# A change to a kernel

A Trainium2 kernel in raw Bass. Each change is traced through the code before it is run; then its result is given, and at the end why.

## The inputs

From the reference program:

~~~python
kernel_name = 'mk_early_fusion_d1_tok_img768_r4_a693d9'
~~~

The reference program's inputs, by name, type and shape:

~~~text
x: float32 [64, 12, 224, 224]
txt: float32 [64, 32, 192]
L0_tok_channel_weights: float32 [12, 192]
L0_attn_norm_scale: float32 [192]
L0_attn_norm_bias: float32 [192]
L0_attn_W_attn: float32 [192, 576]
L0_attn_b_attn: float32 [576]
L0_attn_W_proj: float32 [192, 192]
L0_attn_b_proj: float32 [192]
L0_attn_sinks: float32 [12]
L0_attn_rezero: float32 [1]
L0_ffn_gate_w: float32 [8, 192]
L0_ffn_w13: float32 [8, 1024, 192]
L0_ffn_w2: float32 [8, 192, 512]
L0_ffn_norm_w: float32 [8, 192]
~~~

## The kernel

This version passes the check below. Parts that the changes do not touch are left out, as marked.

~~~python
import math
from contextlib import ExitStack
import numpy as np
import concourse.bass as bass
from concourse import mybir
IMG, PATCH, CH = 224, 16, 12
SIDE = IMG // PATCH
HALF = PATCH // 2
GRP = 4
NG = CH // GRP
XP = GRP * SIDE * 2
XF = HALF * IMG
D = 192
HEADS, HD = 12, 16
PAIRS = HEADS // 2
TXT = 32
T = SIDE * SIDE + TXT
TT = T // 2
IMG1 = SIDE * SIDE - TT
C = D // 2
C1 = C + 1
E, TOPK, HID = 8, 2, 512
NEG = -1e30
FAR = 1 << 20
RW = 204
COL_W, COL_ID = D, D + E
LN_EPS, RMS_EPS = 1e-5, 1e-6
SUB = 4
ROWS = TT * SUB
def capacity(tokens):
    return int(math.ceil(1.25 * TOPK * tokens / E))
# ... lines 32 to 58 left out
    filler = np.zeros((TT, 2, 2, RW), np.uint32)
    for par in range(2):
# ... lines 61 to 77 left out
CONST_NAMES = ["cos", "sin", "ident", "mask_q0", "mask_q1", "mask_k", "sel", "split", "small",
               "before", "patch", "filler"]
class Batch:
    def __init__(self, half, par, lag=0):
        self.par = (par - lag) % 2
        self.half = half + (par - lag) // 2
        self.b = 2 * half + (par - lag)
    def ago(self, n):
        return Batch(self.half, self.par, n)
def wait(eng, sem, value):
    if not (isinstance(value, int) and value <= 0):
        eng.wait_ge(sem, value)
def hold(eng, sem, value, held):
    if not (isinstance(value, int) and value <= 0):
        eng.wait_ge(sem, value)
        eng.sem_inc(held, 1)
def build(nc, x, txt, chan_w, norm_scale, norm_bias, w_attn, b_attn, w_proj, b_proj, sinks,
          rezero, gate_t, w13_t, w2_t, norm_w_t, const, out):
    fp32, fp32r, bf16 = mybir.dt.float32, mybir.dt.float32r, mybir.dt.bfloat16
    u32 = mybir.dt.uint32
    ALU, ACT, AX = mybir.AluOpType, mybir.ActivationFunctionType, mybir.AxisListType
    B = x.shape[0]
    TOKENS = B * T
    CAP = capacity(TOKENS)
    SLOTS = E * CAP
    FILLS = CAP // T
    TILES = CAP // ROWS
    assert FILLS * T == CAP and TILES * ROWS == CAP and TILES % 2 == 0 and B % 2 == 0
    assert CAP % (2 * T) == 0
    moe_rows = nc.dram_tensor("moe_rows", [SLOTS + ROWS, RW], fp32).ap()
    ctx = ExitStack()
    with ctx:
        def sb(name, shape, dt=fp32):
            return ctx.enter_context(nc.sbuf_tensor(name, shape, dt))
        def sem(name):
            return ctx.enter_context(nc.semaphore(name))
        bank = [ctx.enter_context(nc.psum_tensor(f"bank{i}", [128, 512], fp32)) for i in range(8)]
# ... lines 115 to 125 left out
        before = sb("before", [TT, TT], bf16)
        ones = sb("ones", [TT, TT], bf16)
        patch = sb("patch", [XP, SIDE])
        filler = sb("filler", [TT, 2, 2, RW], u32)
# ... lines 130 to 197 left out
        taken = 0
        def view(parts, a, b):
            nonlocal taken
            taken += a * b
            assert taken <= 2 * NG * XF
            return arena[0:parts, taken - a * b:taken].rearrange("p (a b) -> p a b", a=a)
        w_raw = view(128, 2, 2 * HID)
        xr = [view(TT, SUB, RW) for _ in range(2)]
        z = view(TT, SUB, 256)
        act_g = view(128, 2, ROWS)
        hid = view(128, 4, ROWS)
        y = view(TT, SUB, D)
        ys = [view(TT, SUB, D) for _ in range(2)]
        nw = sb("nw", [128, 2])
        w_hi = [sb(f"w_hi{i}", [128, 2, 2 * HID], fp32r) for i in range(2)]
        w_lo = [sb(f"w_lo{i}", [128, 2, 2 * HID], fp32r) for i in range(2)]
        w_dn = [prob[:, 4 * D * i:4 * D * (i + 1)].rearrange("p (j n) -> p j n", j=4) for i in range(2)]
        sq = prob[0:TT, 8 * D:(8 + SUB) * D].rearrange("p (s n) -> p s n", s=SUB)
        ssum = sb("ssum", [TT, SUB])
        rms = sb("rms", [TT, SUB])
        rms2 = sb("rms2", [TT, SUB])
        za_hi = sb("za_hi", [128, ROWS], fp32r)
        za_lo = sb("za_lo", [128, ROWS], fp32r)
        zb_hi = sb("zb_hi", [128, ROWS], fp32r)
        zb = sb("zb", [128, ROWS], fp32r)
        w_slot = sb("w_slot", [TT, SUB])
        who = [sb(f"who{i}", [TT, SUB], u32) for i in range(2)]
        loaded = sem("loaded")
        staged = sem("staged")
        unstaged = sem("unstaged")
        cleared = sem("cleared")
        prepared = sem("prepared")
# ... lines 230 to 232 left out
        held = sem("held")
# ... lines 234 to 239 left out
        spare_set = sem("spare_set")
# ... lines 241 to 276 left out
        w_loaded = sem("w_loaded")
        w_rounded = sem("w_rounded")
        w_split = sem("w_split")
        rows_loaded = [sem(f"rows_loaded{i}") for i in range(2)]
        squared, rms_sum, rms_made, z_scaled, z_made = (sem(n) for n in ("squared", "rms_sum", "rms_made", "z_scaled", "z_made"))
        za_turned, zb_turned = sem("za_turned"), sem("zb_turned")
        za_rounded, zb_rounded = sem("za_rounded"), sem("zb_rounded")
        za_split, zb_split = sem("za_split"), sem("zb_split")
        gate_up = [sem(f"gate_up{j}") for j in range(4)]
        silued = sem("silued")
        hid_made = [sem(f"hid_made{j}") for j in range(4)]
        down = sem("down")
        y_added, y_weighted = sem("y_added"), sem("y_weighted")
        added = [sem(f"added{i}") for i in range(2)]
        N_SMALL = 21
        MASKS = 5
        def setup_sync(sp):
            for dst, src in (
                (cos[:, :, :], const["cos"]), (sin[:, :, :], const["sin"]), (ident[:, :], const["ident"]),
# ... lines 296 to 304 left out
            ):
                with nc.allow_non_contiguous_dma(reason="columns of a few vectors"):
                    sp.dma_start(dst, src).then_inc(loaded, 16)
            for g in range(NG):
                sp.dma_start(chan[:, g, :], chan_w[GRP * g:GRP * (g + 1), :].unsqueeze(1)
                             .to_broadcast([GRP, SIDE * 2, D])).then_inc(loaded, 16)
            sp.wait_ge(cleared, 1)
            sp.dma_start(w_out[0:C, :, :], w_proj.rearrange("(c p) n -> p c n", p=C)).then_inc(loaded, 16)
# ... lines 313 to 316 left out
            for n, (name, parts, width) in enumerate((("mask_q0", TT, 4 * TT), ("mask_q1", TT, 2 * T),
# ... lines 318 to 321 left out
                if len(src.shape) == 3:
                    src = src.rearrange("p a b -> p (a b)")
                sp.dma_start(staging[0:parts, 0:width], src).then_inc(staged, 16)
            sp.wait_ge(loaded, 16 * N_SMALL)
            sp.dma_start(out[TOKENS:TOKENS + ROWS, :].rearrange("(p s) n -> p s n", s=SUB),
                         filler[:, 0, 0, 0:D].bitcast(fp32).unsqueeze(1).to_broadcast([TT, SUB, D])
                         ).then_inc(spare_set, 16)
            sp.dma_start(moe_rows[SLOTS:SLOTS + ROWS, :].rearrange("(a p s) n -> p a (s n)", p=TT, s=2),
                         filler[:, 0:ROWS // T, :, :].bitcast(fp32).rearrange("p a s n -> p a (s n)")
                         ).then_inc(spare_set, 16)
            sp.wait_ge(folded, 1)
            sp.dma_start(w_qkv[C:C1, 1, :], b_fold[:, :]).then_inc(bias_placed, 16)
        x_img = x.rearrange("b (g c) (q r) w -> b (c q) g (r w)", g=NG, r=HALF)
        out_b = out[0:TOKENS, :].rearrange("(b t p) n -> b p t n", t=2, p=TT)
        rows_e = moe_rows[0:SLOTS, :].rearrange("(e f p s) n -> f p e (s n)", e=E, p=TT, s=2)
        def load_image(sp, at):
            wait(sp, x_pooled, NG * (at.b - 1))
            sp.dma_start(xin[at.par][:, :, :], x_img[at.b, :, :, :]).then_inc(x_loaded[at.par], 16)
        def load_text(sp, at):
            wait(sp, ln1_done, at.b - 1)
            wait(sp, h_kept, at.b - 1)
            sp.dma_start(h[at.par][IMG1:TT, 1, :], txt[at.b, :, :]).then_inc(txt_loaded[at.par], 16)
        def fill_slots(sp, at):
            wait(sp, filled[at.par], 16 * at.half)
            sp.dma_start(rows_e[at.b, :, :, :],
                         filler[:, at.par, :, :].bitcast(fp32).rearrange("p s n -> p (s n)")
                         .unsqueeze(1).to_broadcast([TT, E, 2 * RW])).then_inc(filled[at.par], 16)
        def store_h2(sp, at):
            sp.wait_ge(h2_made, at.b + 1)
            sp.dma_start(out_b[at.b, :, :, :], h2[at.par][:, :, :]).then_inc(h2_stored[at.par], 16)
        def setup_vector(dve):
            n = 0
            def done(ins):
                nonlocal n
                n += 1
                ins.then_inc(step0, 1)
            nc.vector.memset(sink_key[:, :], 0.0)
            nc.vector.memset(minus_half[:, :], -0.5)
            nc.vector.memset(w_out[:, :, :], 0.0).then_inc(cleared, 1)
            for tile in (w_qkv[C:C1, :, :], k_t[:, :, :, :].bitcast(fp32), q_t[:, :, :].bitcast(fp32),
                         shift[:, :, :], seen[:, :], val[0][:, :, :, :], val[1][:, :, :, :], row[0][:, :, :],
                         row[1][:, :, :]):
                nc.vector.memset(tile, 0.0)
            done(nc.vector.memset(ones[:, :], 1.0))
            dve.wait_ge(step0, n)
            for tile in (xn[:, :, :, C:C1], yn[:, :, :, C:C1], shift[:, :, 2 * HEADS:2 * HEADS + 2],
                         val[0][:, :, :, HD:HD + 1], val[1][:, :, :, HD:HD + 1]):
                nc.vector.memset(tile, 1.0)
            dve.wait_ge(loaded, 16 * N_SMALL)
            for k, (dst, parts, width) in enumerate((
                    (mask_q0[:, :, :], TT, 4 * TT), (mask_q1[:, :, :], TT, 2 * T), (mask_k[:, :, :], TT, 4 * TT),
                    (sel[:, :, :], 128, HEADS * (TT + 1)), (before[:, :], TT, TT))):
                dve.wait_ge(staged, 16 * (k + 1))
                src = staging[0:parts, 0:width]
                if len(dst.shape) == 3:
                    src = src.rearrange("p (a b) -> p a b", a=dst.shape[1])
                nc.vector.tensor_copy(dst, src).then_inc(unstaged, 1)
            nc.vector.tensor_copy(ident_r[:, :], ident[:, :])
            nc.vector.tensor_scalar(sink_tok[:, :], sink_tok[:, :], 4.0, None, ALU.mult)
            done(nc.vector.tensor_scalar(sink_ones[:, :], sink_key[:, :], 4.0, None, ALU.mult))
            nc.vector.tensor_copy(token[:, :], small[0:TT, 2 * E:2 * E + 2])
            dve.wait_ge(step0, n)
            done(nc.vector.tensor_copy(sink_hi[:, :], sink_ones[:, :]))
            dve.wait_ge(step0, n)
            done(nc.vector.scalar_tensor_tensor(out=sink_ones[:, :], in0=sink_hi[:, :].bitcast(fp32), scalar=split[:, 3:4],
                                                in1=sink_ones[:, :], op0=ALU.mult, op1=ALU.add))
            dve.wait_ge(step0, n)
            dve.wait_ge(unstaged, 4)
            sink_col = staging[:, 0:HEADS]
            dve.wait_ge(unstaged, 5)
            done(nc.vector.tensor_copy(sink_col, sel[:, :, TT:TT + 1].bitcast(fp32).rearrange("p a b -> p (a b)")))
            dve.wait_ge(step0, n)
            sink_at = sel[:, :, TT:TT + 1].rearrange("p a b -> p (a b)")
            done(nc.vector.tensor_tensor(sink_at, sink_ones[:, :], sink_col, ALU.add))
            dve.wait_ge(fold_done, 1)
            nc.vector.tensor_tensor(b_fold[:, 0:288], bank[0][0:1, 0:288], b_row[:, 0:288], ALU.add)
            nc.vector.tensor_tensor(b_fold[:, 288:576], bank[1][0:1, 0:288], b_row[:, 288:576],
                                    ALU.add).then_inc(folded, 1)
            for c in range(2):
                nc.vector.tensor_scalar(w_qkv[0:C, c, :], w_qkv[0:C, c, :], scale_col[:, c:c + 1], None, ALU.mult)
            nc.vector.tensor_scalar(w_out[:, :, :], w_out[:, :, :], rez[:, 0:1], None,
                                    ALU.mult).then_inc(prepared, 1)
            dve.wait_ge(prepared, 1)
            dve.wait_ge(step0, n)
        def setup_tensor(pe):
            pe.wait_ge(loaded, 16 * N_SMALL)
            for half in range(2):
                for c in range(2):
                    last = nc.tensor.matmul(bank[half][0:1, 0:288], bias_col[:, c:c + 1],
                                            w_qkv[0:C, c, 288 * half:288 * (half + 1)],
                                            start=(c == 0), stop=(c == 1))
            last.then_inc(fold_done, 1)
            pe.wait_ge(prepared, 1)
            pe.wait_ge(bias_placed, 16)
        TURNS = (0, 3, 1, 4, 2, 5)
        def pool_image(dve, at, g):
            if g == 0:
                dve.wait_ge(x_loaded[at.par], 16 * (at.half + 1))
                wait(dve, x_spread, at.b - 1)
            ins = nc.vector.tensor_reduce(
                pooled[at.par][:, g, :], xin[at.par][:, g, :].rearrange("p (r j c) -> p j r c", r=HALF, c=PATCH),
                AX.XY, ALU.add)
            ins.then_inc(x_pooled, 1)
        def norm1_stats(dve, at):
# ... lines 426 to 436 left out
            nc.vector.tensor_scalar(var1[:, :], mv1[:, :, 1:2].rearrange("p a b -> p (a b)"), LN_EPS, None,
                                    ALU.add).then_inc(ln1_step, 1)
        def norm1_apply(dve, at):
            n = at.b + 1
            dve.wait_ge(ln1_step, 4 * n)
            wait(dve, xn_turned, n - 1)
            for t in range(2):
                ins = nc.vector.tensor_scalar(xn[:, t, :, 0:C], h[at.par][:, t, :].rearrange("p (c k) -> p c k", c=2),
                                              mv1[:, t, 0:1], rstd1[:, t:t + 1], ALU.subtract, ALU.mult)
            ins.then_inc(ln1_done, 1)
        def rotate(dve, at, t):
            n = at.b + 1
            dve.wait_ge(qk_made[t], n)
            wait(dve, qk_rotated[t], 2 * at.b)
            src = bank[6 + t][0:TT, 0:2 * D]
            nc.vector.tensor_tensor(rot_c[:, t, :].rearrange("p (a k) -> p a k", k=8), src.rearrange("p (a k) -> p a k", k=8),
                                    cos[:, t, :].unsqueeze(1).to_broadcast([TT, 48, 8]), ALU.mult)
            nc.vector.tensor_tensor(rot_s[:, t, :].rearrange("p (a k) -> p a k", k=16), src.rearrange("p (a k) -> p a k", k=16),
                                    sin[:, t, :].unsqueeze(1).to_broadcast([TT, 24, 16]), ALU.mult).then_inc(qk_read[t], 1)
        def split_qk(dve, at, r):
            dve.wait_ge(qk_rounded, 6 * at.b + r + 1)
# ... lines 458 to 475 left out
        def max_scores(dve, at, k):
# ... lines 477 to 482 left out
            else:
                kk = k - 3
                dst, src = top[:, 1, 2 * kk:2 * kk + 2], bank[(k + 2) % 4][0:TT, 0:2 * T].rearrange("p (a n) -> p a n", a=2)
            nc.vector.tensor_reduce(dst, src, AX.X, ALU.max).then_inc(maxed[k], 1)
        def make_shift(dve, at):
            n = at.b + 1
# ... lines 489 to 496 left out
        def split_shift(dve, at):
            dve.wait_ge(shift_rounded, at.b + 1)
            nc.vector.scalar_tensor_tensor(out=shift_t[:, :], in0=shift_hi[:, :].bitcast(fp32), scalar=split[:, 2:3],
                                           in1=bank[5][:, 0:T], op0=ALU.mult, op1=ALU.add).then_inc(shift_ready, 1)
        def normalize(dve, at, t):
            n = at.b + 1
            dve.wait_ge(y_turned[t], n)
            src = bank[4 + t][0:TT, 0:3 * 128].rearrange("p (a k) -> p a k", k=32)
            nc.vector.reciprocal(rden[:, t, :], src[:, :, HD:HD + 1].rearrange("p a b -> p (a b)")).then_inc(den_ready, 1)
            dve.wait_ge(den_ready, 2 * at.b + t + 1)
            if t == 0:
# ... lines 508 to 512 left out
        def residual(dve, at):
            n = at.b + 1
            dve.wait_ge(projected, n)
            dve.wait_ge(h_kept, n)
            wait(dve, h2_stored[at.par], 16 * at.half)
            nc.vector.tensor_tensor(h2[at.par][:, :, :], bank[5][0:TT, 0:2 * D].rearrange("p (t n) -> p t n", t=2),
                                    h_keep[:, :, :], ALU.add).then_inc(h2_made, 1)
        def norm2_stats(dve, at):
            n = at.b + 1
# ... lines 522 to 530 left out
            nc.vector.tensor_scalar(var2[:, :], mv2[:, :, 1:2].rearrange("p a b -> p (a b)"), LN_EPS, None,
                                    ALU.add).then_inc(ln2_step, 1)
        def norm2_apply(dve, at):
            n = at.b + 1
            dve.wait_ge(ln2_step, 4 * n)
            wait(dve, scattered[at.par], 64 * at.half)
            for t in range(2):
                ins = nc.vector.tensor_scalar(row[at.par][:, t, 0:D], h2[at.par][:, t, :], mv2[:, t, 0:1], rstd2[:, t:t + 1],
                                              ALU.subtract, ALU.mult)
            ins.then_inc(ln2_done, 1)
        def choose(dve, at):
# ... lines 542 to 560 left out
            wait(dve, seen_counted, at.b)
            nc.vector.tensor_tensor(hot_sum[:, :, :], hot[:, :, 0, :], hot[:, :, 1, :], ALU.add).then_inc(hots_summed, 1)
        def weigh(dve, at):
            n = at.b + 1
# ... lines 565 to 602 left out
        def spread_patches(pool, at):
            wait(pool, h_summed, at.b)
            for g in range(NG):
                pool.wait_ge(x_pooled, NG * at.b + g + 1)
                ins = nc.gpsimd.tensor_tensor(spread[:, g, :].rearrange("p (i j) -> p i j", j=SIDE),
                                              pooled[at.par][:, g, :].unsqueeze(1).to_broadcast([XP, SIDE, SIDE]),
                                              patch[:, :].unsqueeze(2).to_broadcast([XP, SIDE, SIDE]), ALU.mult)
            ins.then_inc(x_spread, 1)
        def inverse_std(pool, at, var, rstd, ln_step):
            pool.wait_ge(ln_step, 4 * at.b + 3)
            nc.gpsimd.tensor_tensor(rstd[:, :], var[:, :], minus_half[:, 0:2], ALU.pow).then_inc(ln_step, 1)
# ... lines 614 to 624 left out
        def copy_h(act, at):
            n = at.b + 1
            act.wait_ge(h_summed, n)
            wait(act, ln1_done, at.b - 1)
            wait(act, h_kept, at.b - 1)
            nc.scalar.activation(h[at.par][:, 0, :], bank[6][0:TT, 0:D], ACT.Copy)
            nc.scalar.activation(h[at.par][0:IMG1, 1, :], bank[6][0:IMG1, D:2 * D], ACT.Copy).then_inc(h_copied, 1)
        def keep_h(act, at):
            act.wait_ge(h_copied, at.b + 1)
            act.wait_ge(txt_loaded[at.par], 16 * (at.half + 1))
            wait(act, h2_made, at.b)
            nc.scalar.activation(h_keep[:, :, :], h[at.par][:, :, :], ACT.Copy).then_inc(h_kept, 1)
        def copy_xn(act, at):
            act.wait_ge(xn_turned, at.b + 1)
            wait(act, v_made, at.b)
            nc.scalar.activation(xn_t[:, :, :], bank[7][0:C1, 0:2 * T].rearrange("p (c n) -> p c n", c=2),
                                 ACT.Copy).then_inc(xn_ready, 1)
        def copy_v(act, at):
            act.wait_ge(v_made, at.b + 1)
            wait(act, attended[2], at.b - 1)
            nc.scalar.activation(val[at.par][0:TT, :, :, 0:HD].rearrange("p t a k -> p (t a) k"),
                                 bank[6][0:TT, 0:2 * D].rearrange("p (a k) -> p a k", k=HD), ACT.Copy).then_inc(v_ready, 1)
        def round_qk(act, at, r):
            n = at.b + 1
            act.wait_ge(qk_turned[r], n)
            if r >= 2:
                act.wait_ge(qk_split[r - 2], n)
            else:
                wait(act, qk_split[r + 4], at.b)
            nc.scalar.activation(rounded[r % 2][:, :], bank[r % 4][:, 0:4 * TT], ACT.Copy).then_inc(qk_rounded, 1)
        def round_shift(act, at):
            act.wait_ge(shift_turned, at.b + 1)
            wait(act, shift_ready, at.b)
            nc.scalar.activation(shift_hi[:, :], bank[5][:, 0:T], ACT.Copy).then_inc(shift_rounded, 1)
# ... lines 659 to 671 left out
        def copy_y(act, at):
            act.wait_ge(attended[2], at.b + 1)
            wait(act, y_turned[1], at.b)
            nc.scalar.activation(y_t[:, 0:2, :], bank[4][:, 0:2 * T].rearrange("p (a n) -> p a n", a=2), ACT.Copy)
            nc.scalar.activation(y_t[:, 2, :], bank[5][:, 0:T], ACT.Copy).then_inc(y_copied, 1)
        def copy_yn(act, at):
            act.wait_ge(yn_turned, at.b + 1)
            wait(act, projected, at.b)
            nc.scalar.activation(yn_t[:, :, :], bank[4][0:C1, 0:2 * T].rearrange("p (c n) -> p c n", c=2),
                                 ACT.Copy).then_inc(yn_ready, 1)
        def copy_xf(act, at):
            act.wait_ge(xf_turned, at.b + 1)
            wait(act, gated, at.b)
            nc.scalar.activation(xf_t[:, :, :], bank[4][0:C, 0:2 * T].rearrange("p (c n) -> p c n", c=2),
                                 ACT.Copy).then_inc(xf_ready, 1)
        def exp_gap(act, at):
            act.wait_ge(gaps_made, at.b + 1)
            wait(act, weights_made, at.b)
            nc.scalar.activation(gexp[:, :], gap[:, :], ACT.Exp).then_inc(gate_exp, 1)
# ... lines 691 to 700 left out
        def turn_xn(pe, at):
            n = at.b + 1
            pe.wait_ge(ln1_done, n)
            wait(pe, qk_read[1], at.b)
            for c in range(2):
                for t in range(2):
                    ins = nc.tensor.transpose(bank[7][0:C1, T * c + TT * t:T * c + TT * (t + 1)], xn[:, t, c, :], ident[0:TT, 0:TT])
            ins.then_inc(xn_turned, 1)
        def make_qk(pe, at, t):
            n = at.b + 1
            pe.wait_ge(xn_ready, n)
            for c in range(2):
                ins = nc.tensor.matmul(bank[6 + t][0:TT, 0:2 * D], xn_t[:, c, TT * t:TT * (t + 1)], w_qkv[:, c, 0:2 * D],
                                       start=(c == 0), stop=(c == 1))
            ins.then_inc(qk_made[t], 1)
        def make_v(pe, at):
            n = at.b + 1
            pe.wait_ge(qk_read[0], n)
            for t in range(2):
                for c in range(2):
                    ins = nc.tensor.matmul(bank[6][0:TT, D * t:D * (t + 1)], xn_t[:, c, TT * t:TT * (t + 1)],
                                           w_qkv[:, c, 2 * D:3 * D], start=(c == 0), stop=(c == 1))
            ins.then_inc(v_made, 1)
# ... lines 724 to 762 left out
        def turn_shift(pe, at):
            n = at.b + 1
            pe.wait_ge(shift_made, n)
            wait(pe, h2_made, at.b)
            for t in range(2):
                ins = nc.tensor.transpose(bank[5][:, TT * t:TT * (t + 1)], shift[:, t, :], ident[0:TT, 0:TT])
            ins.then_inc(shift_turned, 1)
# ... lines 770 to 810 left out
        def after(at, n=1):
            return min(at.b + 1 + n, B) if isinstance(at.b, int) else at.b + 1 + n
        def turn_y(pe, at, t):
            n = at.b + 1
            if t == 0:
                pe.wait_ge(y_copied, n)
            for g in range(3):
                ins = nc.tensor.transpose(bank[4 + t][0:TT, 128 * g:128 * (g + 1)], y_t[:, g, TT * t:TT * (t + 1)], ident[:, :])
            ins.then_inc(y_turned[t], 1)
        def turn_yn(pe, at):
            n = at.b + 1
            pe.wait_ge(y_normed, 2 * n)
            for c in range(2):
                for t in range(2):
                    ins = nc.tensor.transpose(bank[4][0:C1, T * c + TT * t:T * c + TT * (t + 1)], yn[:, t, c, :], ident[0:TT, 0:TT])
            ins.then_inc(yn_turned, 1)
        def project(pe, at):
            n = at.b + 1
            pe.wait_ge(yn_ready, n)
            for t in range(2):
                for c in range(2):
                    ins = nc.tensor.matmul(bank[5][0:TT, D * t:D * (t + 1)], yn_t[:, c, TT * t:TT * (t + 1)], w_out[:, c, :],
                                           start=(c == 0), stop=(c == 1))
            ins.then_inc(projected, 1)
        def turn_xf(pe, at):
            n = at.b + 1
            pe.wait_ge(ln2_done, n)
            for c in range(2):
                for t in range(2):
                    ins = nc.tensor.transpose(bank[4][0:C, T * c + TT * t:T * c + TT * (t + 1)], row[at.par][:, t, C * c:C * (c + 1)],
                                              ident[0:TT, 0:TT])
            ins.then_inc(xf_turned, 1)
        def gate_logits(pe, at):
            n = at.b + 1
            pe.wait_ge(xf_ready, n)
            pe.wait_ge(shift_ready, after(at))
            for t in range(2):
                for c in range(2):
                    ins = nc.tensor.matmul(bank[5][0:TT, E * t:E * (t + 1)], xf_t[:, c, TT * t:TT * (t + 1)], gate[:, c, :],
                                           start=(c == 0), stop=(c == 1))
            ins.then_inc(gated, 1)
# ... lines 852 to 1004 left out
        PEEL = 6
        def steps(eng, step):
            def one(half, par, known):
                i = 2 * half + par if known else None
                step(eng, *(Batch(half, par, lag) if not known or 0 <= i - lag < B else None for lag in range(4)))
            for i in range(PEEL):
                one(i // 2, i % 2, True)
            with eng.Fori(PEEL // 2, B // 2) as half:
                one(half, 0, False)
                one(half, 1, False)
            for i in range(B, B + 3):
                one(i // 2, i % 2, True)
        def pass1_sync(sp):
            def one(half, par, fill, known=None):
                p, a, z = (Batch(half, par, lag) if known is None or 0 <= known - lag < B else None for lag in (0, 1, 3))
                if p:
                    load_image(sp, p)
                if a:
                    load_text(sp, a)
                if fill:
                    fill_slots(sp, p)
                if z:
                    store_h2(sp, z)
            for i in range(PEEL):
                one(i // 2, i % 2, i < FILLS, i)
            with sp.Fori(PEEL // 2, FILLS // 2) as half:
                one(half, 0, True)
                one(half, 1, True)
            with sp.Fori(FILLS // 2, B // 2) as half:
                one(half, 0, False)
                one(half, 1, False)
            for i in range(B, B + 3):
                one(i // 2, i % 2, False, i)
# ... lines 1038 to 1061 left out
        def scatter_waits(pool, z, fill):
            if fill or (fill is None and z.b < FILLS):
                pool.wait_ge(filled[z.par], 16 * (z.half + 1))
            else:
                pool.wait_ge(filled[z.par], 16 * (FILLS // 2))
            scatter_rows(pool, z)
        def scatter_rows(pool, at):
            pool.wait_ge(row_whole, at.b + 1)
            hold(pool, routed, at.b + 1, held)
            for t in range(2):
                for k in range(TOPK):
                    nc.gpsimd.indirect_dma_start(
                        out=moe_rows[0:SLOTS, :],
                        out_offset=bass.IndirectOffsetOnAxis(ap=slot[at.par][:, 2 * t + k:2 * t + k + 1], axis=0),
                        in_=row[at.par][:, t, :], in_offset=None, bounds_check=SLOTS - 1, oob_is_err=False,
                    ).then_inc(scattered[at.par], 16)
        rows_n = moe_rows.rearrange("(n p s) w -> n p s w", p=TT, s=SUB)
        def load_expert(sp, e):
            sp.wait_ge(w_split, e) if not isinstance(e, int) or e else None
            if not isinstance(e, int) or e:
                sp.wait_ge(down, TILES * (e - 1)) if not isinstance(e, int) or e > 1 else None
            for dst, src in ((w_raw[:, 0, :], w13_t[e, 0:128, :]), (w_raw[0:64, 1, :], w13_t[e, 128:D, :]),
                             (w_raw[64:128, 1, :], w13_t[e, 128:D, :]),
                             (nw[:, 0:1], norm_w_t[e, 0:128, :]), (nw[0:64, 1:2], norm_w_t[e, 128:D, :]),
                             (nw[64:128, 1:2], norm_w_t[e, 128:D, :])):
                sp.dma_start(dst, src).then_inc(w_loaded, 16)
        def load_down(sp, e, par):
            sp.dma_start(w_dn[par][:, :, :], w2_t[e, :, :].rearrange("(j p) n -> p j n", p=128)).then_inc(w_loaded, 16)
        def load_rows(sp, n, par, pair):
            wait(sp, y_weighted, n - 1)
            wait(sp, z_made, n - 1)
            sp.dma_start(xr[par][:, :, :], rows_n[n, :, :, :]).then_inc(rows_loaded[par], 16)
        def round_expert(act, e, par):
            act.wait_ge(w_loaded, 112 * (e + 1))
            wait(act, down, TILES * (e - 1))
            for c in range(2):
                ins = nc.scalar.activation(w_hi[par][:, c, :], w_raw[:, c, :], ACT.Copy, scale=nw[:, c:c + 1])
            ins.then_inc(w_rounded, 1)
        def split_expert(dve, e, par):
            dve.wait_ge(w_rounded, e + 1)
            for c in range(2):
                ins = nc.vector.scalar_tensor_tensor(out=w_lo[par][:, c, :], in0=w_raw[:, c, :], scalar=nw[:, c:c + 1],
                                                     in1=w_hi[par][:, c, :].bitcast(fp32), op0=ALU.mult, op1=ALU.subtract)
            ins.then_inc(w_split, 1)
        def square_rows(act, n, par, pair):
            act.wait_ge(rows_loaded[par], 16 * (pair + 1))
            wait(act, rms_sum, n)
            for s in range(SUB):
                ins = nc.scalar.activation(sq[:, s, :], xr[par][:, s, 0:D], ACT.Square, accum_out=ssum[:, s:s + 1])
            ins.then_inc(squared, 1)
        def make_z(dve, n, par):
            dve.wait_ge(squared, n + 1)
            nc.vector.tensor_scalar(rms[:, :], ssum[:, :], 1.0 / D, RMS_EPS / 4.0, ALU.mult, ALU.add).then_inc(rms_sum, 1)
            dve.wait_ge(rms_made, n + 1)
            wait(dve, zb_turned, n)
            for s in range(SUB):
                ins = nc.vector.tensor_scalar(z[:, s, 0:D], xr[par][:, s, 0:D], rms2[:, s:s + 1], None, ALU.mult)
            ins.then_inc(z_scaled, 1)
            dve.wait_ge(z_scaled, n + 1)
            nc.vector.tensor_copy(z[:, :, D:256], z[:, :, 128:D]).then_inc(z_made, 1)
        def turn_z(pe, n):
            pe.wait_ge(z_made, n + 1)
            wait(pe, za_split, n)
            wait(pe, zb_split, n)
            for s in range(SUB):
                ins = nc.tensor.transpose(bank[4][:, TT * s:TT * (s + 1)], z[:, s, 0:128], ident[0:TT, 0:TT])
            ins.then_inc(za_turned, 1)
            for s in range(SUB):
                ins = nc.tensor.transpose(bank[5][:, TT * s:TT * (s + 1)], z[:, s, 128:256], ident[0:TT, 0:TT])
            ins.then_inc(zb_turned, 1)
        def round_z(act, n):
            act.wait_ge(za_turned, n + 1)
            nc.scalar.activation(za_hi[:, :], bank[4][:, 0:ROWS], ACT.Copy).then_inc(za_rounded, 1)
            act.wait_ge(zb_turned, n + 1)
            nc.scalar.activation(zb_hi[:, :], bank[5][:, 0:ROWS], ACT.Copy).then_inc(zb_rounded, 1)
        def split_z(dve, n):
            dve.wait_ge(za_rounded, n + 1)
            nc.vector.tensor_tensor(za_lo[:, :], bank[4][:, 0:ROWS], za_hi[:, :].bitcast(fp32), ALU.subtract).then_inc(za_split, 1)
            dve.wait_ge(zb_rounded, n + 1)
            nc.vector.tensor_copy(zb[0:64, :], zb_hi[0:64, :].bitcast(fp32))
            nc.vector.tensor_tensor(zb[64:128, :], bank[5][64:128, 0:ROWS], zb_hi[64:128, :].bitcast(fp32),
                                    ALU.subtract).then_inc(zb_split, 1)
        def expert_up(pe, n, e_par, j):
            if j == 0:
                pe.wait_ge(za_split, n + 1)
# ... lines 1147 to 1160 left out
            ins.then_inc(gate_up[j], 1)
        def silu(act, n, j):
            act.wait_ge(gate_up[j], n + 1)
            if j >= 2:
                act.wait_ge(hid_made[j - 2], n + 1)
            else:
                wait(act, hid_made[j + 2], n)
            nc.scalar.activation(act_g[:, j % 2, :], bank[2 * (j % 2)][:, 0:ROWS], ACT.Silu).then_inc(silued, 1)
        def make_hid(dve, n, j):
            dve.wait_ge(silued, 4 * n + j + 1)
            if j == 0:
                wait(dve, down, n)
            nc.vector.tensor_tensor(hid[:, j, :], bank[2 * (j % 2) + 1][:, 0:ROWS], act_g[:, j % 2, :], ALU.mult).then_inc(hid_made[j], 1)
        def expert_down(pe, n, e_par):
            wait(pe, y_added, n)
            for j in range(4):
                pe.wait_ge(hid_made[j], n + 1)
                for s in range(SUB):
                    ins = nc.tensor.matmul(bank[6 + s // 2][0:TT, D * (s % 2):D * (s % 2 + 1)], hid[:, j, TT * s:TT * (s + 1)],
                                           w_dn[e_par][:, j, :], start=(j == 0 and s % 2 == 0), stop=(j == 3),
                                           skip_group_check=True)
            ins.then_inc(down, 1)
        def weigh_rows(dve, n, par, pair, e):
            dve.wait_ge(down, n + 1)
            wait(dve, added[par], 16 * SUB * pair)
            for s in range(0, SUB, 2):
                ins = nc.vector.tensor_tensor(y[:, s:s + 2, :], bank[6 + s // 2][0:TT, 0:2 * D].rearrange("p (s n) -> p s n", s=2),
                                              xr[par][:, s:s + 2, 0:D], ALU.add)
            nc.vector.tensor_copy(w_slot[:, :].unsqueeze(2), xr[par][:, :, bass.ds(COL_W + e, 1)])
            nc.vector.tensor_copy(who[par][:, :].unsqueeze(2), xr[par][:, :, COL_ID:COL_ID + 1].bitcast(u32)).then_inc(y_added, 1)
            dve.wait_ge(y_added, n + 1)
            for s in range(SUB):
                ins = nc.vector.tensor_scalar(ys[par][:, s, :], y[:, s, :], w_slot[:, s:s + 1], None, ALU.mult)
            ins.then_inc(y_weighted, 1)
        def inverse_rms(pool, n):
            pool.wait_ge(rms_sum, n + 1)
            nc.gpsimd.tensor_tensor(rms2[:, :], rms[:, :], minus_half[:, 0:SUB], ALU.pow).then_inc(rms_made, 1)
        def add_rows(pool, n, par, pair):
            pool.wait_ge(y_weighted, n + 1)
            if par:
                hold(pool, added[0], 16 * SUB * (pair + 1), held)
            else:
                hold(pool, added[1], 16 * SUB * pair, held)
            for s in range(SUB):
                nc.gpsimd.indirect_dma_start(
                    out=out[:, :], out_offset=bass.IndirectOffsetOnAxis(ap=who[par][:, s:s + 1], axis=0),
                    in_=ys[par][:, s, :], in_offset=None, bounds_check=TOKENS + ROWS - 1, oob_is_err=True,
                    compute_op=ALU.add).then_inc(added[par], 16)
        PT = TILES // 2
        def over_tiles(eng, tile, between=None):
            def expert(e, e_par):
                def pair_of(k):
                    pair = e * PT + k
                    for par in range(2):
                        tile(2 * pair + par, e, e_par, par, pair)
                pair_of(0)
                if between:
                    between(e + 1, 1 - e_par)
                with eng.Fori(1, PT) as k:
                    pair_of(k)
            expert(0, 0)
            expert(1, 1)
            with eng.Fori(1, E // 2) as e2:
                expert(2 * e2, 0)
                expert(2 * e2 + 1, 1)
        def ahead(n, par, pair):
            return n + 1, 1 - par, pair + par
        block = ctx.enter_context(nc.Block())
        @block.sync
        def _(sp):
            setup_sync(sp)
            pass1_sync(sp)
            sp.wait_ge(x_pooled, NG * B)
            sp.wait_ge(attended[2], B)
            load_expert(sp, 0)
            load_down(sp, 0, 0)
            for par in range(2):
                sp.wait_ge(scattered[par], 64 * (B // 2))
            load_rows(sp, 0, 0, 0)
            def tile(n, e, e_par, par, pair):
                n1, par1, pair1 = ahead(n, par, pair)
                sp.wait_ge(z_made, n)
                sp.wait_ge(y_weighted, n)
                sp.dma_start(xr[par1][:, :, :], rows_n[n1, :, :, :]).then_inc(rows_loaded[par1], 16)
            def between(e, par):
                hold(sp, w_split, e, held)
                hold(sp, down, TILES * (e - 1), held)
                for dst, src in ((w_raw[:, 0, :], w13_t[e, 0:128, :]), (w_raw[0:64, 1, :], w13_t[e, 128:D, :]),
                                 (w_raw[64:128, 1, :], w13_t[e, 128:D, :]),
                                 (nw[:, 0:1], norm_w_t[e, 0:128, :]), (nw[0:64, 1:2], norm_w_t[e, 128:D, :]),
                                 (nw[64:128, 1:2], norm_w_t[e, 128:D, :]),
                                 (w_dn[par][:, :, :], w2_t[e, :, :].rearrange("(j p) n -> p j n", p=128))):
                    sp.dma_start(dst, src).then_inc(w_loaded, 16)
            over_tiles(sp, tile, between)
        @block.gpsimd
        def _(pool):
            pool.wait_ge(prepared, 1)
            pass1_gpsimd(pool)
            for par in range(2):
                pool.wait_ge(h2_stored[par], 16 * (B // 2))
            pool.wait_ge(spare_set, 32)
            inverse_rms(pool, 0)
            def tile(n, e, e_par, par, pair):
                inverse_rms(pool, n + 1)
                add_rows(pool, n, par, pair)
            over_tiles(pool, tile)
            for par in range(2):
                pool.wait_ge(added[par], 16 * SUB * E * PT)
        @block.vector
        def _(dve):
            setup_vector(dve)
            steps(dve, step_vector)
            split_expert(dve, 0, 0)
            make_z(dve, 0, 0)
            split_z(dve, 0)
            def tile(n, e, e_par, par, pair):
                n1, par1, pair1 = ahead(n, par, pair)
                make_hid(dve, n, 0)
                make_hid(dve, n, 1)
                make_z(dve, n1, par1)
                make_hid(dve, n, 2)
                make_hid(dve, n, 3)
                split_z(dve, n1)
                weigh_rows(dve, n, par, pair, e)
            over_tiles(dve, tile, lambda e, par: split_expert(dve, e, par))
        @block.scalar
        def _(act):
            act.wait_ge(prepared, 1)
            steps(act, step_scalar)
            round_expert(act, 0, 0)
            square_rows(act, 0, 0, 0)
            round_z(act, 0)
            def tile(n, e, e_par, par, pair):
                n1, par1, pair1 = ahead(n, par, pair)
                silu(act, n, 0)
                silu(act, n, 1)
                square_rows(act, n1, par1, pair1)
                silu(act, n, 2)
                silu(act, n, 3)
                round_z(act, n1)
            over_tiles(act, tile, lambda e, par: round_expert(act, e, par))
        @block.tensor
        def _(pe):
            setup_tensor(pe)
            steps(pe, step_tensor)
            pe.wait_ge(w_split, 1)
            turn_z(pe, 0)
            def tile(n, e, e_par, par, pair):
                if par == 0:
                    pe.wait_ge(w_split, e + 1)
                for j in range(4):
                    expert_up(pe, n, e_par, j)
                turn_z(pe, n + 1)
                expert_down(pe, n, e_par)
            over_tiles(pe, tile)
def kernel(**inputs):
    import concourse.bacc as bacc
    from concourse.bass_utils import run_bass_kernel_spmd
    def host(name):
        return np.asarray(inputs[name])
# ... lines 1321 to 1339 left out
    for name, a in list(arrays.items()) + [("const_" + k, v) for k, v in fixed.items()]:
        a = np.ascontiguousarray(a)
        feeds[f"in_{name}"] = a
        aps[name] = nc.dram_tensor(f"in_{name}", a.shape, mybir.dt.from_np(a.dtype), kind="ExternalInput").ap()
    out = nc.dram_tensor("out", [tokens + ROWS, D], mybir.dt.float32, kind="ExternalOutput").ap()
# ... lines 1345 to 1348 left out
~~~

## The check

Each version is built for the chip and then run in the instruction-level simulator with its race detector on. The run must end, and the outputs must be finite and agree with the reference within bounds. A version can fail by a data race, a semaphore race, a deadlock, NaN or inf, wrong values, a read of memory that it has not written, or a refusal by the build. The simulator fills memory that was never written with NaN and refuses most reads of bytes that still belong to an earlier tile.

## Change 1, to the kernel above

~~~diff
--- before.py
+++ after.py
@@ -104,7 +104,7 @@
     TILES = CAP // ROWS
     assert FILLS * T == CAP and TILES * ROWS == CAP and TILES % 2 == 0 and B % 2 == 0
     assert CAP % (2 * T) == 0
-    moe_rows = nc.dram_tensor("moe_rows", [SLOTS + ROWS, RW], fp32).ap()
+    moe_rows = nc.dram_tensor("moe_rows", [SLOTS + 2 * ROWS, RW], fp32).ap()
     ctx = ExitStack()
     with ctx:
         def sb(name, shape, dt=fp32):
@@ -206,7 +206,7 @@
         z = view(TT, SUB, 256)
         act_g = view(128, 2, ROWS)
         hid = view(128, 4, ROWS)
-        y = view(TT, SUB, D)
+        xw = view(TT, SUB, D)
         ys = [view(TT, SUB, D) for _ in range(2)]
         nw = sb("nw", [128, 2])
         w_hi = [sb(f"w_hi{i}", [128, 2, 2 * HID], fp32r) for i in range(2)]
@@ -220,7 +220,7 @@
         za_lo = sb("za_lo", [128, ROWS], fp32r)
         zb_hi = sb("zb_hi", [128, ROWS], fp32r)
         zb = sb("zb", [128, ROWS], fp32r)
-        w_slot = sb("w_slot", [TT, SUB])
+        w_slot = [sb(f"w_slot{i}", [TT, SUB]) for i in range(2)]
         who = [sb(f"who{i}", [TT, SUB], u32) for i in range(2)]
         loaded = sem("loaded")
         staged = sem("staged")
@@ -286,7 +286,7 @@
         silued = sem("silued")
         hid_made = [sem(f"hid_made{j}") for j in range(4)]
         down = sem("down")
-        y_added, y_weighted = sem("y_added"), sem("y_weighted")
+        numbered, x_weighted, y_weighted = sem("numbered"), sem("x_weighted"), sem("y_weighted")
         added = [sem(f"added{i}") for i in range(2)]
         N_SMALL = 21
         MASKS = 5
@@ -326,9 +326,9 @@
             sp.dma_start(out[TOKENS:TOKENS + ROWS, :].rearrange("(p s) n -> p s n", s=SUB),
                          filler[:, 0, 0, 0:D].bitcast(fp32).unsqueeze(1).to_broadcast([TT, SUB, D])
                          ).then_inc(spare_set, 16)
-            sp.dma_start(moe_rows[SLOTS:SLOTS + ROWS, :].rearrange("(a p s) n -> p a (s n)", p=TT, s=2),
-                         filler[:, 0:ROWS // T, :, :].bitcast(fp32).rearrange("p a s n -> p a (s n)")
-                         ).then_inc(spare_set, 16)
+            sp.dma_start(moe_rows[SLOTS:SLOTS + 2 * ROWS, :].rearrange("(a p s) n -> p a (s n)", p=TT, s=2),
+                         filler[:, 0, :, :].bitcast(fp32).rearrange("p s n -> p (s n)").unsqueeze(1)
+                         .to_broadcast([TT, 2 * ROWS // T, 2 * RW])).then_inc(spare_set, 16)
             sp.wait_ge(folded, 1)
             sp.dma_start(w_qkv[C:C1, 1, :], b_fold[:, :]).then_inc(bias_placed, 16)
         x_img = x.rearrange("b (g c) (q r) w -> b (c q) g (r w)", g=NG, r=HALF)
@@ -1076,20 +1076,14 @@
                         in_=row[at.par][:, t, :], in_offset=None, bounds_check=SLOTS - 1, oob_is_err=False,
                     ).then_inc(scattered[at.par], 16)
         rows_n = moe_rows.rearrange("(n p s) w -> n p s w", p=TT, s=SUB)
-        def load_expert(sp, e):
-            sp.wait_ge(w_split, e) if not isinstance(e, int) or e else None
-            if not isinstance(e, int) or e:
-                sp.wait_ge(down, TILES * (e - 1)) if not isinstance(e, int) or e > 1 else None
+        def load_expert(sp, e, par):
             for dst, src in ((w_raw[:, 0, :], w13_t[e, 0:128, :]), (w_raw[0:64, 1, :], w13_t[e, 128:D, :]),
                              (w_raw[64:128, 1, :], w13_t[e, 128:D, :]),
                              (nw[:, 0:1], norm_w_t[e, 0:128, :]), (nw[0:64, 1:2], norm_w_t[e, 128:D, :]),
-                             (nw[64:128, 1:2], norm_w_t[e, 128:D, :])):
+                             (nw[64:128, 1:2], norm_w_t[e, 128:D, :]),
+                             (w_dn[par][:, :, :], w2_t[e, :, :].rearrange("(j p) n -> p j n", p=128))):
                 sp.dma_start(dst, src).then_inc(w_loaded, 16)
-        def load_down(sp, e, par):
-            sp.dma_start(w_dn[par][:, :, :], w2_t[e, :, :].rearrange("(j p) n -> p j n", p=128)).then_inc(w_loaded, 16)
-        def load_rows(sp, n, par, pair):
-            wait(sp, y_weighted, n - 1)
-            wait(sp, z_made, n - 1)
+        def load_rows(sp, n, par):
             sp.dma_start(xr[par][:, :, :], rows_n[n, :, :, :]).then_inc(rows_loaded[par], 16)
         def round_expert(act, e, par):
             act.wait_ge(w_loaded, 112 * (e + 1))
@@ -1110,8 +1104,6 @@
                 ins = nc.scalar.activation(sq[:, s, :], xr[par][:, s, 0:D], ACT.Square, accum_out=ssum[:, s:s + 1])
             ins.then_inc(squared, 1)
         def make_z(dve, n, par):
-            dve.wait_ge(squared, n + 1)
-            nc.vector.tensor_scalar(rms[:, :], ssum[:, :], 1.0 / D, RMS_EPS / 4.0, ALU.mult, ALU.add).then_inc(rms_sum, 1)
             dve.wait_ge(rms_made, n + 1)
             wait(dve, zb_turned, n)
             for s in range(SUB):
@@ -1119,6 +1111,21 @@
             ins.then_inc(z_scaled, 1)
             dve.wait_ge(z_scaled, n + 1)
             nc.vector.tensor_copy(z[:, :, D:256], z[:, :, 128:D]).then_inc(z_made, 1)
+        def mean_square(dve, n, par, e):
+            hold(dve, squared, n + 1, held)
+            nc.vector.tensor_copy(w_slot[par][:, :].unsqueeze(2), xr[par][:, :, bass.ds(COL_W + e, 1)])
+            nc.vector.tensor_scalar(rms[:, :], ssum[:, :], 1.0 / D, RMS_EPS / 4.0, ALU.mult, ALU.add).then_inc(rms_sum, 1)
+        def take_numbers(dve, n, par, pair):
+            dve.wait_ge(rows_loaded[par], 16 * (pair + 1))
+            wait(dve, added[par], 16 * SUB * pair)
+            nc.vector.tensor_copy(who[par][:, :].unsqueeze(2),
+                                  xr[par][:, :, COL_ID:COL_ID + 1].bitcast(u32)).then_inc(numbered, 1)
+        def weigh_x(act, n, par):
+            act.wait_ge(rms_sum, n + 1)
+            wait(act, y_weighted, n)
+            for s in range(SUB):
+                ins = nc.scalar.activation(xw[:, s, :], xr[par][:, s, 0:D], ACT.Copy, scale=w_slot[par][:, s:s + 1])
+            ins.then_inc(x_weighted, 1)
         def turn_z(pe, n):
             pe.wait_ge(z_made, n + 1)
             wait(pe, za_split, n)
@@ -1172,7 +1179,7 @@
                 wait(dve, down, n)
             nc.vector.tensor_tensor(hid[:, j, :], bank[2 * (j % 2) + 1][:, 0:ROWS], act_g[:, j % 2, :], ALU.mult).then_inc(hid_made[j], 1)
         def expert_down(pe, n, e_par):
-            wait(pe, y_added, n)
+            wait(pe, y_weighted, n)
             for j in range(4):
                 pe.wait_ge(hid_made[j], n + 1)
                 for s in range(SUB):
@@ -1180,23 +1187,20 @@
                                            w_dn[e_par][:, j, :], start=(j == 0 and s % 2 == 0), stop=(j == 3),
                                            skip_group_check=True)
             ins.then_inc(down, 1)
-        def weigh_rows(dve, n, par, pair, e):
+        def weigh_rows(dve, n, par):
             dve.wait_ge(down, n + 1)
-            wait(dve, added[par], 16 * SUB * pair)
-            for s in range(0, SUB, 2):
-                ins = nc.vector.tensor_tensor(y[:, s:s + 2, :], bank[6 + s // 2][0:TT, 0:2 * D].rearrange("p (s n) -> p s n", s=2),
-                                              xr[par][:, s:s + 2, 0:D], ALU.add)
-            nc.vector.tensor_copy(w_slot[:, :].unsqueeze(2), xr[par][:, :, bass.ds(COL_W + e, 1)])
-            nc.vector.tensor_copy(who[par][:, :].unsqueeze(2), xr[par][:, :, COL_ID:COL_ID + 1].bitcast(u32)).then_inc(y_added, 1)
-            dve.wait_ge(y_added, n + 1)
+            dve.wait_ge(x_weighted, n + 1)
             for s in range(SUB):
-                ins = nc.vector.tensor_scalar(ys[par][:, s, :], y[:, s, :], w_slot[:, s:s + 1], None, ALU.mult)
+                ins = nc.vector.scalar_tensor_tensor(
+                    out=ys[par][:, s, :], in0=bank[6 + s // 2][0:TT, D * (s % 2):D * (s % 2 + 1)], scalar=w_slot[par][:, s:s + 1],
+                    in1=xw[:, s, :], op0=ALU.mult, op1=ALU.add)
             ins.then_inc(y_weighted, 1)
         def inverse_rms(pool, n):
             pool.wait_ge(rms_sum, n + 1)
             nc.gpsimd.tensor_tensor(rms2[:, :], rms[:, :], minus_half[:, 0:SUB], ALU.pow).then_inc(rms_made, 1)
         def add_rows(pool, n, par, pair):
             pool.wait_ge(y_weighted, n + 1)
+            pool.wait_ge(numbered, n + 1)
             if par:
                 hold(pool, added[0], 16 * SUB * (pair + 1), held)
             else:
@@ -1212,12 +1216,14 @@
                 def pair_of(k):
                     pair = e * PT + k
                     for par in range(2):
-                        tile(2 * pair + par, e, e_par, par, pair)
+                        next_e = e + 1 if par and isinstance(k, int) and k == PT - 1 else e
+                        tile(2 * pair + par, e, e_par, par, pair, next_e)
                 pair_of(0)
                 if between:
                     between(e + 1, 1 - e_par)
-                with eng.Fori(1, PT) as k:
+                with eng.Fori(1, PT - 1) as k:
                     pair_of(k)
+                pair_of(PT - 1)
             expert(0, 0)
             expert(1, 1)
             with eng.Fori(1, E // 2) as e2:
@@ -1232,25 +1238,20 @@
             pass1_sync(sp)
             sp.wait_ge(x_pooled, NG * B)
             sp.wait_ge(attended[2], B)
-            load_expert(sp, 0)
-            load_down(sp, 0, 0)
+            load_expert(sp, 0, 0)
             for par in range(2):
                 sp.wait_ge(scattered[par], 64 * (B // 2))
-            load_rows(sp, 0, 0, 0)
-            def tile(n, e, e_par, par, pair):
-                n1, par1, pair1 = ahead(n, par, pair)
-                sp.wait_ge(z_made, n)
-                sp.wait_ge(y_weighted, n)
-                sp.dma_start(xr[par1][:, :, :], rows_n[n1, :, :, :]).then_inc(rows_loaded[par1], 16)
+            for par in range(2):
+                load_rows(sp, par, par)
+            def tile(n, e, e_par, par, pair, next_e):
+                sp.wait_ge(z_made, n + 1)
+                sp.wait_ge(x_weighted, n + 1)
+                sp.wait_ge(numbered, n + 1)
+                load_rows(sp, n + 2, par)
             def between(e, par):
                 hold(sp, w_split, e, held)
                 hold(sp, down, TILES * (e - 1), held)
-                for dst, src in ((w_raw[:, 0, :], w13_t[e, 0:128, :]), (w_raw[0:64, 1, :], w13_t[e, 128:D, :]),
-                                 (w_raw[64:128, 1, :], w13_t[e, 128:D, :]),
-                                 (nw[:, 0:1], norm_w_t[e, 0:128, :]), (nw[0:64, 1:2], norm_w_t[e, 128:D, :]),
-                                 (nw[64:128, 1:2], norm_w_t[e, 128:D, :]),
-                                 (w_dn[par][:, :, :], w2_t[e, :, :].rearrange("(j p) n -> p j n", p=128))):
-                    sp.dma_start(dst, src).then_inc(w_loaded, 16)
+                load_expert(sp, e, par)
             over_tiles(sp, tile, between)
         @block.gpsimd
         def _(pool):
@@ -1260,7 +1261,7 @@
                 pool.wait_ge(h2_stored[par], 16 * (B // 2))
             pool.wait_ge(spare_set, 32)
             inverse_rms(pool, 0)
-            def tile(n, e, e_par, par, pair):
+            def tile(n, e, e_par, par, pair, next_e):
                 inverse_rms(pool, n + 1)
                 add_rows(pool, n, par, pair)
             over_tiles(pool, tile)
@@ -1270,18 +1271,21 @@
         def _(dve):
             setup_vector(dve)
             steps(dve, step_vector)
+            mean_square(dve, 0, 0, 0)
+            make_z(dve, 0, 0)
             split_expert(dve, 0, 0)
-            make_z(dve, 0, 0)
             split_z(dve, 0)
-            def tile(n, e, e_par, par, pair):
+            take_numbers(dve, 0, 0, 0)
+            def tile(n, e, e_par, par, pair, next_e):
                 n1, par1, pair1 = ahead(n, par, pair)
+                mean_square(dve, n1, par1, next_e)
                 make_hid(dve, n, 0)
-                make_hid(dve, n, 1)
                 make_z(dve, n1, par1)
-                make_hid(dve, n, 2)
-                make_hid(dve, n, 3)
+                for j in range(1, 4):
+                    make_hid(dve, n, j)
                 split_z(dve, n1)
-                weigh_rows(dve, n, par, pair, e)
+                take_numbers(dve, n1, par1, pair1)
+                weigh_rows(dve, n, par)
             over_tiles(dve, tile, lambda e, par: split_expert(dve, e, par))
         @block.scalar
         def _(act):
@@ -1290,13 +1294,13 @@
             round_expert(act, 0, 0)
             square_rows(act, 0, 0, 0)
             round_z(act, 0)
-            def tile(n, e, e_par, par, pair):
+            def tile(n, e, e_par, par, pair, next_e):
                 n1, par1, pair1 = ahead(n, par, pair)
+                square_rows(act, n1, par1, pair1)
                 silu(act, n, 0)
-                silu(act, n, 1)
-                square_rows(act, n1, par1, pair1)
-                silu(act, n, 2)
-                silu(act, n, 3)
+                weigh_x(act, n, par)
+                for j in range(1, 4):
+                    silu(act, n, j)
                 round_z(act, n1)
             over_tiles(act, tile, lambda e, par: round_expert(act, e, par))
         @block.tensor
@@ -1305,7 +1309,7 @@
             steps(pe, step_tensor)
             pe.wait_ge(w_split, 1)
             turn_z(pe, 0)
-            def tile(n, e, e_par, par, pair):
+            def tile(n, e, e_par, par, pair, next_e):
                 if par == 0:
                     pe.wait_ge(w_split, e + 1)
                 for j in range(4):
~~~

### Trace

1. The hunks in order.
- `moe_rows` grows from `SLOTS + ROWS` to `SLOTS + 2 * ROWS`.
- Arena view `y` becomes `xw`, same shape. `w_slot` becomes a pair.
- Semaphore `y_added` goes; `numbered` and `x_weighted` come.
- The spare fill covers 2*ROWS rows from a broadcast of `filler[:, 0]`.
- `load_expert` takes in the `w_dn` load; `load_down` goes; `load_rows` loses its waits.
- `make_z` loses its head, which becomes `mean_square` (with the `w_slot[par]` copy). New: `take_numbers`, `weigh_x`.
- `expert_down` waits `y_weighted`. `weigh_rows` fuses into one `scalar_tensor_tensor` per s on banks 6/7. `add_rows` also waits `numbered`.
- `over_tiles` peels the last pair and passes `next_e`.
- SP prefetches tile n+2 into `xr[par]`. The DVE and ACT orders change.

2. Shapes and bounds. TT=114, T=228, ROWS=456. Destination `(a p s)` over 912 rows gives a=4, so [114, 4, 408]. The source is [114, 408] broadcast to `2 * ROWS // T` = 4. They match. The last tile is n=E*TILES-1 and SP reads tile E*TILES+1; `rows_n` has E*TILES+2 tiles, so the read is inside. Are these spare bytes written before SP reads them, given that SP never waits `spare_set`? Pool waits `spare_set` 32 before `inverse_rms(pool, 0)`, which feeds `rms_made`, then `z_made`, and SP waits `z_made` n+1 >= 1 before any tile-body load. The first two loads are real slots, issued after `scattered[par]` reaches 64*(B/2) for both parities. Ordered.

3. Loop peel. The asserts force 71.25*B to be an even multiple of 456, so B is a multiple of 64 and PT is at least 5. Pairs run 0, then 1..PT-2, then PT-1: each once. `next_e` is e+1 only for par=1, k=PT-1, which is exactly where n+1 belongs to the next expert. For the last expert next_e=8, so the column is 192+8=200, inside RW=204. It reads the id bits as fp32; `w_slot` for tile E*TILES is never used by `weigh_x`. The printed lines do not show the filler contents, but a small id gives a finite tiny number.

4. `xr[par]` overwrite by load n+2. Readers of tile n: `square_rows`, the `w_slot` copy, the `make_z` scaling, `weigh_x` and `take_numbers`. SP waits `z_made`, `x_weighted` and `numbered`, each n+1. `squared` precedes `mean_square`, whose `rms_sum` leads to `rms_made` and `z_made`; the `w_slot` copy precedes all of that on DVE. All readers are covered. For n=0 the load of tile 2 needs values 1, 1, 1. Both waits on `rows_loaded[par]` for tile n are finished before the next load is issued, so two loads never share the semaphore in flight.

5. `w_slot[par]`. `mean_square(n+1)` writes the slot last read by `weigh_x(n-1)` on ACT and `weigh_rows(n-1)` on DVE. DVE waited `x_weighted` n inside `weigh_rows(n-1)`, before the write, so ACT is clear. The DVE reader is an earlier instruction of a strict FIFO engine. Read after write: ACT waits `rms_sum` n+1, whose increment sits on the `tensor_scalar` issued after the copy. DVE itself reads it as a pointer scalar, which the Trainium skill's Vector page warns is stale without a semaphore or an intervening operation. `dve.wait_ge(x_weighted, n + 1)` passes only after ACT saw `rms_sum` n+1, and many DVE operations intervene.

6. `xw`, `ssum`, `rms`, `rms2`.
- `xw`: ACT writes after `y_weighted` n, thus after `weigh_rows(n-1)`; DVE reads after `x_weighted` n+1. Its first write, after `rms_sum` 1, follows all DVE reads of the old arena.
- `ssum`: ACT's `square_rows(n+1)` waits `rms_sum` n+1.
- `rms`: `mean_square(n+1)` comes after `make_z(n)`, which waited `rms_made` n+1, so Pool has read it.
- `rms2`: Pool writes for n+1 after `rms_sum` n+2, behind `make_z(n)`, which waited on its own `z_scaled`.

7. `ys[par]` and `who[par]`. The wait `added[par]` 64*pair moved into `take_numbers`. At tile 1 DVE calls it for n=2, par 0, pair 1: `added[0]` >= 64, all four DMAs of tile 0. `who[0]` is written then, and `ys[0]` in tile 2 after that. `add_rows(2)` waits `numbered` 3 and `y_weighted` 3. Can later increments on `added[0]` meet the wait? They come from `add_rows(2)`, which needs `numbered` 3, after the wait. Closed.

8. PSUM and legality. `expert_down(n)` waits `y_weighted` n, and that increment follows the last read of banks 6/7 by `weigh_rows(n-1)`. The fused op has one PSUM input, one SBUF input and an SBUF pointer scalar, all starting at partition 0. ACT Copy with a pointer scale is legal. Arithmetic: bank*w + x*w equals (bank+x)*w up to rounding.

9. Deadlock, prologue. ACT rounds expert 0 and squares tile 0; DVE makes the mean square; Pool makes `rms_made` 1; DVE makes z, then splits the weights; PE, held at `w_split` 1, then turns z; ACT rounds; DVE splits z and takes numbers. No cycle.

10. Deadlock, middle tile n. ACT's first operation needs tile n+1 loaded; SP issued that in its tile n-1 on values n, all reached by the end of tile n-1. DVE `mean_square(n+1)` then proceeds. ACT `silu(0)` lets `make_hid(0)` run; `make_z(n+1)` needs `rms_made` n+2 and `zb_turned` n+1. Pool must first pass `add_rows(n-1)`, whose `y_weighted` n and `numbered` n are already reached. `weigh_x(n)` needs `y_weighted` n, also reached. Remaining silus and `make_hid` alternate, PE turns z after `expert_up`, then downs. The waits within `expert_up` are left out. No cycle among the printed lines.

11. Expert change. After pair 0 of expert e-1, SP holds on `w_split` e and `down` TILES*(e-1), both earlier work; its preceding waits concern that pair only, which ACT and DVE finish before `round_expert(e)` and `split_expert(e)`. `w_loaded` grows by 7*16=112 per expert, as `round_expert` expects.

12. The end. The load of tile E*TILES+1 is never waited for. It writes only `xr[1]`, whose readers were waited for, and nothing reads it afterwards. A complaint about an unfinished transfer cannot be decided from the printed lines. `held` gains DVE increments; no printed line waits on it, and SP and Pool already share it.

13. Forecast: a pass. The riskiest new access is the two-tile-ahead DMA into `xr[par]`, closed by the `z_made`, `x_weighted` and `numbered` waits at n+1. Remaining doubt lies with the unwaited last load, the unseen filler and the left-out `expert_up` lines.

Verdict before the run: it passes the check (chance of passing: 84 in 100).

### Result

The version failed with a data race.

~~~text
RaceCondition: Single-core race (core 0)
WRITE(w_slot0) without proper synchronization with prior op READ(w_slot0) which is DVE instruction #4801, but this WRITE is only synchronized with DVE instructions through #4796.
Prior Instruction I-3058 : DVE TensorScalarPtr wait:S[x_weighted]>=1 out=[dt.float32@arena_set+8208:[[10752, 114], [1, 192]]] in=[dt.float32@bank6_set:[[512, 114], [1, 192]], dt.float32@w_slot0_set:[[4, 114], [1, 1]], dt.float32@arena_set+7440:[[10752, 114], [1, 192]]] op0=AluOpType.mult reverse0=False op1=AluOpType.add reverse1=False apply_transpose=False is_tensor_scalar_addr=False is_scalar_tensor_tensor=True is_tensor_tensor_scan=False negate_second_output=False 
Current Instruction I-3064 : DVE TensorCopy out=[dt.float32@w_slot0_set:[[4, 114], [1, 4]]] in=[dt.float32@arena_set+2240:[[10752, 114], [204, 4]]] 
~~~

## Trying a fix

The earlier operation, DVE #4801 (I-3058), is `weigh_rows(0)` at s=0: it waits `x_weighted` >= 1, reads bank 6 and takes `w_slot0` as its scalar. The later write, I-3064, is the `w_slot[par]` copy of `mean_square(2)`, issued in tile 1. By then DVE is synchronized only through its own #4796, because neither `squared` >= 3 nor any earlier wait depends on `y_weighted` 1. The change put the copy ahead of the hidden work and let `weigh_rows` read the slot late; step 5 trusted the FIFO order of the engine, which the check does not accept. For tile n the last reader is `weigh_rows(n-2)`, whose last operation raises `y_weighted` to n-1. Waiting for that in `mean_square` covers all four reads. `xw`, `who`, `ys`, `rms` and `z` already have such chains.

~~~diff
--- before.py
+++ after.py
@@ -1113,4 +1113,5 @@
             nc.vector.tensor_copy(z[:, :, D:256], z[:, :, 128:D]).then_inc(z_made, 1)
         def mean_square(dve, n, par, e):
+            wait(dve, y_weighted, n - 1)
             hold(dve, squared, n + 1, held)
             nc.vector.tensor_copy(w_slot[par][:, :].unsqueeze(2), xr[par][:, :, bass.ds(COL_W + e, 1)])
~~~

The copy for tile 2 now follows `y_weighted` 1, and every later copy follows the matching `weigh_rows`. The awaited increment comes from earlier DVE work and further ones come after the wait, so neither a deadlock nor a semaphore race arises; tiles 0 and 1 skip it. The wait stands before `hold`, so the copy with the dynamic column keeps its form. Remaining doubt: the last unwaited load, the spare rows and left-out lines, none reached yet by the failing run. Chance of passing: 86 in 100.

The patched version failed with a semaphore race.

~~~text
SemaphoreRace: The program ends on core 0 but no engine of the core is ordered after these semaphore increments. Wait for each on core 0 before the program ends (a plain Pool drain also waits for Pool's own DMAs):
  semaphore $225 rows_loaded1: SP (I-641) (incremented it to 656)
~~~

### A second try, on top of the first

The first cause held: the race on `w_slot0` is gone, and the message now names an end-of-program fault that it had hidden. `tile` on SP issues `load_rows(sp, n + 2, par)`, so the last body, n = E*TILES-1 with par 1, loads tile E*TILES+1 and raises `rows_loaded[1]`. The count 656 is 16*41: E*PT = 40 real odd tiles, for PT = 5 at B = 64, plus this one. ACT squares and DVE numbers tiles only up to E*TILES, an even tile, so both stop at 640 on this semaphore. The two-tile prefetch set it off; step 12 left it undecided. A repair needs one engine to wait for 16*(E*PT+1). SP issued the load and has nothing left to do, so the wait goes after its `over_tiles`. `rows_loaded[0]` has its last wait in `square_rows`.

~~~diff
--- before.py
+++ after.py
@@ -1255,4 +1255,5 @@
                 load_expert(sp, e, par)
             over_tiles(sp, tile, between)
+            sp.wait_ge(rows_loaded[1], 16 * (E * PT + 1))
         @block.gpsimd
         def _(pool):
~~~

All 41 loads on `rows_loaded[1]` are issued before the wait, so 656 is reached and SP ends after the last increment. No kernel line follows on SP, and its wait is met by loads already issued, so no cycle arises. The message lists only this semaphore, so the other ends appear ordered. What remains is the comparison of values, where the fused operation changes only rounding. Chance of passing: 93 in 100.

The patched version passed the check.

The runs bear out both causes, and the two waits together suffice for the check; the patched version was not run on a chip. The patch cures both faults and keeps the two-tile prefetch. "none reached yet" is false: tile 0 had run left-out `expert_up` lines. "has its last wait in `square_rows`" is false: `take_numbers` on DVE waits for the same count on `rows_loaded[0]` later.

## Why change 1 failed

The race message gives the first rule: a DVE write has to be tied by a wait or an explicit drain to a prior DVE read of the same bytes, even though both are on the same engine. Before the change SP's wait on `y_weighted`, ahead of each load, supplied that tie to the single `w_slot`.

The second message gives the other rule: some engine has to be ordered after each DMA increment before the program ends. Before the change the last load was that of tile E*TILES, and `square_rows` waited for it.

Harm on a chip is not settled (not run). The Trainium skill's page "VectorE: DVE Perf Modes" measures stale data on a same-engine read after a write, and its page "TensorE: Matmul & The Clock Gate" calls VectorE strict FIFO; the hazard here is a write after a read.

The trace in hindsight. Step 5 went wrong: "The DVE reader is an earlier instruction of a strict FIFO engine." It took queue order for the ordering the checker wants, though the same step asked for a semaphore or an intervening operation for read-after-write. Its `x_weighted` argument covers only ACT's read.

The printed code showed the gap. In the passing kernel SP waited `sp.wait_ge(y_weighted, n)` before loading tile n+1, `square_rows` waited for that load, and `make_z(n+1)` waited `squared` n+2 before `weigh_rows(n)` rewrote `w_slot`. The change removed `y_weighted` from SP's waits. The new chain reaches only `x_weighted` n, whose `weigh_x(n-1)` waited `y_weighted` n-1. That orders `mean_square(n+1)` after `weigh_rows(n-2)`, while `weigh_rows(n-1)` was the last to read the slot.

Step 4 checked SP's new waits only for `xr[par]` and did not ask what else the dropped wait had ordered.

Step 12 saw that the last load is never waited for and found that its data could do no harm, but it left a complaint about the unfinished transfer undecided. The missing wait itself was the second fault, and the patched version adds it on SP.

To carry over. When a prefetch change drops a wait such as `y_weighted` from the loader, follow every semaphore chain that passed through it, including those ordering a small tile's rewrite after its read on the same engine. This race detector does not accept DVE queue order for a write after a read. When the prefetch reaches further ahead, also find the wait that covers its last load before the program ends.
